# Token mixer, routed experts, convolution, linear attention and feed-forward blocks

A Trainium2 kernel in raw Bass, and a series of changes to it. Each change is traced through the code, then its result is given.

The kernel takes eight sequences in four blocks of two and runs each block through `mix` and `route`, `moe`, `moe_out`, `conv`, four `att` layers, `ffn` and `ter`. Every engine except SP has its own in-order program of generators, and `weave` interleaves their slots, so that the experts of one block run beside the body of the block before; blocks 1 and 2 are passes of a `Fori` loop. Most buffers, such as `x1_t`, `x1F`, `sumx` and the PSUM banks `gate[0]`, `gate[1]`, `up` and `ybank`, exist once and are reused by each block. `Steps` numbers the increments of a semaphore: `after` gives the count at which a named step is done and `before(blk + 1)` the count at which all steps of a block are done. Engines are ordered by waits on these counts and by the order of slots on each queue.

## The inputs

The reference program's inputs, by name, type and shape:

~~~text
L0_attn_x: float32 [8, 256, 128]
L0_attn_W_q: float32 [128, 128]
L0_attn_W_k: float32 [128, 128]
L0_attn_W_v: float32 [128, 128]
L0_ffn_Wr1: float32 [128, 64]
L0_ffn_br1: float32 [64]
L0_ffn_ln_scale: float32 [64]
L0_ffn_ln_bias: float32 [64]
L0_ffn_Wr2: float32 [64, 8]
L0_ffn_br2: float32 [8]
L0_ffn_W1: float32 [8, 128, 1024]
L0_ffn_b1: float32 [8, 1024]
L0_ffn_W2: float32 [8, 512, 128]
L0_ffn_b2: float32 [8, 128]
L1_attn_conv1_w: float32 [512, 1, 5]
L1_attn_conv1_b: float32 [512]
L1_attn_conv2_w: float32 [128, 4, 5]
L1_attn_conv2_b: float32 [128]
L1_attn_ln0_g: float32 [128]
L1_attn_ln0_b: float32 [128]
L1_attn_Wq: float32 [4, 128, 128]
L1_attn_bq: float32 [4, 128]
L1_attn_Wk: float32 [4, 128, 128]
L1_attn_bk: float32 [4, 128]
L1_attn_Wv: float32 [4, 128, 128]
L1_attn_bv: float32 [4, 128]
L1_attn_lnA_g: float32 [4, 128]
L1_attn_lnA_b: float32 [4, 128]
L1_attn_W1: float32 [128, 512]
L1_attn_b1: float32 [512]
L1_attn_W2: float32 [512, 128]
L1_attn_b2: float32 [128]
L1_attn_ln2_g: float32 [128]
L1_attn_ln2_b: float32 [128]
L1_ffn_w1_w: float32 [512, 128]
L1_ffn_w1_s: float32 [512]
L1_ffn_w2_w: float32 [512, 128]
L1_ffn_w2_s: float32 [512]
L1_ffn_h1_w: float32 [512, 512]
L1_ffn_h1_s: float32 [512]
L1_ffn_h2_w: float32 [512, 512]
L1_ffn_h2_s: float32 [512]
L1_ffn_w3_w: float32 [128, 512]
L1_ffn_w3_s: float32 [128]
~~~

## The kernel

This version passes the check below. Parts that the changes do not touch are left out, as marked.

~~~python
from contextlib import ExitStack
import numpy as np
import concourse.bass as bass
from concourse import mybir
F32 = mybir.dt.float32
F32R = mybir.dt.float32r
ALU = mybir.AluOpType
ACT = mybir.ActivationFunctionType
AX = mybir.AxisListType
P = 128
B, N, D = 8, 256, 128
SEQS = 2
H = N // P
T = SEQS * H
W = T * P
BLOCKS = B // SEQS
E, F = 8, 512
FC = F // P
R = D // 2
L = 4
HEADS = 16
HD = D // HEADS
TAPS, PAD = 5, 2
STEPS = E * FC
ROWS = {}
# ... lines 26 to 30 left out
NROWS = _at
class Steps:
    def __init__(self, sem, *steps, unit=1):
        self.sem, self.unit, self.first, self.n = sem, unit, {}, 0
        for name, count in steps:
            self.first[name] = self.n
            self.n += count
    def after(self, blk, name, k=0):
        return self.before(blk) + (self.first[name] + k + 1) * self.unit
    def before(self, blk):
        return blk * (self.n * self.unit) + 1
def norm_steps(name, tiles, affine=False):
    s = [(name + "stats", tiles), (name + "aggr", tiles), (name + "eps", 1), (name + "apply", tiles)]
    return s + ([(name + "gain", 1), (name + "shift", 1)] if affine else [])
MIX_SLOTS, ROUTE_SLOTS, CONV_SLOTS, ATT_SLOTS, FFN_SLOTS = 11, 15, 17, 13, 14
MOE_SLOTS, MOE_OUT_SLOTS, TER_SLOTS = 5 + 2 * (STEPS + 2), 5, 25
BODY_SLOTS = CONV_SLOTS + L * ATT_SLOTS + FFN_SLOTS
HEAD_SLOTS = MIX_SLOTS + ROUTE_SLOTS
def weave(*threads):
    done = [0] * len(threads)
    for r in range(max(end for _, _, _, end in threads)):
        for i, (gen, slots, first, end) in enumerate(threads):
            due = slots if r >= end - 1 else max(0, slots * (r + 1 - first) // (end - first))
            while done[i] < due:
                next(gen, None)
                done[i] += 1
    for gen, _, _, _ in threads:
        assert next(gen, "end") == "end", "a stage has more slots than it says"
def chain(*gens):
    for gen in gens:
        yield from gen
def build(nc, x_in, out, a):
    ctx = ExitStack()
    with ctx:
        def sb(name, shape, dt=F32):
            return ctx.enter_context(nc.sbuf_tensor(name, shape, dt))
        def sem(name):
            return ctx.enter_context(nc.semaphore(name))
        def bank(name):
            return ctx.enter_context(nc.psum_tensor(name, [P, 512], F32))
# ... lines 71 to 119 left out
        ROOM = 9 * 2 * P
# ... lines 121 to 132 left out
                def part(n):
                    self.at += n
                    assert self.at <= ROOM
                    return room[:, q, self.at - n:self.at]
# ... lines 137 to 159 left out
        X = 2
# ... lines 161 to 164 left out
        def col(name, k=0):
            return cols[:, ROWS[name][0] + k:ROWS[name][0] + k + 1]
        x_got = Steps(sem("x_got"), ("x", 1), unit=16)
        out_put = Steps(sem("out_put"), ("out", 1), unit=16)
        def pair(name, *steps):
            return [Steps(sem(f"{name}{q}"), *steps) for q in range(SEQS)]
        mix_pe = pair("mix_pe", ("xT", 1), ("qkv", H), ("mean", 1))
        mix_act = pair("mix_act", ("xF", 1), ("qkv", H))
        mix_vec = pair("mix_vec", ("square", 1), ("ssq", 1), ("clip", 1), ("kv", H), ("q", H), ("sum", 1), *norm_steps("", H))
        mix_pool = pair("mix_pool", ("len", 1), ("rstd", 1))
        route_pe = pair("route_pe", ("x1T", 1), ("h", 1), ("hT", 1), ("logit", 1), ("wT", 1))
# ... lines 176 to 181 left out
        conv_act = pair("conv_act", ("x2F", 1), ("gelu", 4))
        conv_vec = pair("conv_vec", ("tap1", 4 * TAPS), ("tap2", 4 * TAPS), ("c2", 1), ("sum", 1), *norm_steps("", H, True))
        conv_pool = pair("conv_pool", ("pad", 2), ("rstd", 1))
        att_pe = pair("att_pe", *[(f"{i}{s}", n) for i in range(L) for s, n in (
            ("hT", 1), ("qkv", H), ("kmean", 1), ("kv", 1), ("qT", 1), ("o", 1))])
        att_act = pair("att_act", *[(f"{i}{s}", n) for i in range(L) for s, n in (("hF", 1), ("v", H), ("qF", 1))])
        att_vec = pair("att_vec", *[s for i in range(L) for s in (
            (f"{i}swap", 2), (f"{i}den", 1), (f"{i}rot", 1), (f"{i}head", 1), (f"{i}eps6", 1),
            (f"{i}z", 1), (f"{i}kvm", 1), (f"{i}oz", 1), (f"{i}sum", 1), *norm_steps(str(i), H, True))])
        att_pool = pair("att_pool", *[(f"{i}{s}", n) for i in range(L) for s, n in (("plus", 1), ("cos", 1), ("rstd", 1))])
        ffn_pe = pair("ffn_pe", ("hT", 1), ("up", FC), ("down", 1), ("fT", 1))
        ffn_act = pair("ffn_act", ("hF", 1), ("gelu", FC), ("fF", 1))
        ffn_vec = pair("ffn_vec", ("sum", 1), *norm_steps("i", H, True), ("sum2", 1), *norm_steps("o", H))
        ffn_pool = pair("ffn_pool", ("irstd", 1), ("orstd", 1))
        moe_wB = Steps(sem("moe_wB"), ("wB", E))
# ... lines 197 to 200 left out
        moe_pool = Steps(sem("moe_pool"), ("gw", STEPS), ("rstd", 1))
        moe_vec = Steps(sem("moe_vec"), ("wB", E // 2), ("p", STEPS), ("sum", 1), *norm_steps("", T))
        ter_pe = Steps(sem("ter_pe"), ("x3T", 1), ("gu", FC), ("h1", FC), ("h2", FC), ("w3", 1), ("yT", 1))
        ter_act = Steps(sem("ter_act"), ("x3F", 1), ("silu", FC), ("h1", FC), ("h2", FC), ("yF", 1))
        ter_vec = Steps(sem("ter_vec"), ("h", FC), ("sum", 1), *norm_steps("", T))
        ter_pool = Steps(sem("ter_pool"), ("rstd", 1))
        def begin(eng, *counts):
            for c in counts:
                eng.sem_inc(c.sem, 1)
        begun = sem("begun")
        passed = sem("passed")
        early = sem("early")
# ... lines 213 to 217 left out
        def row(v):
            return v.rearrange("(a n) -> a n", a=1).partition_broadcast(P)
        def rows_of(name):
            at, n = ROWS[name]
            return rows[at:at + n, :]
# ... lines 223 to 247 left out
        def chunked(at, c):
            return raw[:, at:at + F * (c if c == FC else 1)].rearrange("p (c i) -> p c i", c=c)
        loads = [[(raw[:, w * F:(w + 1) * F].rearrange("p (c i) -> p c i", c=FC if w < 2 else 1), f"L1_ffn_w{w + 1}_w")
                  for w in range(3)],
                 [(raw[:, 3 * F:3 * F + FC * F].rearrange("p (c i) -> p c i", c=FC), "L1_ffn_h1_w")],
# ... lines 253 to 261 left out
        TERNARY_SLOTS = len(groups) + 1
        def wait_apart(eng, s, value):
            eng.wait_ge(s, value)
            eng.sem_inc(passed, 1)
        def norm_stats(dve, steps, blk, name, src, thread, eps):
            st, mv, ve, _ = stat[thread]
            s, n = steps.sem, src.shape[1]
            for t in range(n):
                nc.vector.bn_stats(st[:, t, :], src[:, t, :]).then_inc(s, 1)
            wait_apart(dve, s, steps.after(blk, name + "stats", n - 1))
            for t in range(n):
                nc.vector.bn_aggr(mv[:, t, :], st[:, t, :]).then_inc(s, 1)
            dve.wait_ge(s, steps.after(blk, name + "aggr", n - 1))
            nc.vector.tensor_scalar(ve[:, 0:n], mv[:, 0:n, 1], eps, None, ALU.add).then_inc(s, 1)
        def norm_power(pool, steps, blk, name, vec, thread, n):
            _, _, ve, rs = stat[thread]
            pool.wait_ge(vec.sem, vec.after(blk, name + "eps"))
            nc.gpsimd.tensor_tensor(rs[:, 0:n], ve[:, 0:n], minus_half[:, 0:n], ALU.pow).then_inc(steps.sem, 1)
        def norm_apply(dve, steps, blk, name, src, dst, thread, power, affine=None):
            _, mv, _, rs = stat[thread]
            s, n = steps.sem, src.shape[1]
            dve.wait_ge(power.sem, power.after(blk, name + "rstd"))
            for t in range(n):
                nc.vector.tensor_scalar(dst[:, t, :], src[:, t, :], mv[:, t, 0:1], rs[:, t:t + 1],
                                        ALU.subtract, ALU.mult).then_inc(s, 1)
            if affine is not None:
                gain, shift = (v.unsqueeze(1).to_broadcast(list(dst.shape)) for v in affine)
                dve.wait_ge(s, steps.after(blk, name + "apply", n - 1))
                nc.vector.tensor_tensor(dst, dst, gain, ALU.mult).then_inc(s, 1)
                dve.wait_ge(s, steps.after(blk, name + "gain"))
                nc.vector.tensor_tensor(dst, dst, shift, ALU.add).then_inc(s, 1)
        def turn(src, bank):
            for t in range(src.shape[1]):
                mm = nc.tensor.transpose(bank[0:src.shape[2], t * P:(t + 1) * P], src[:, t, :], ident[:])
            return mm
        def turn_back(srcF, bank):
            for t in range(srcF.shape[1] // P):
                mm = nc.tensor.transpose(bank[:, t * P:(t + 1) * P], srcF[:, t * P:(t + 1) * P], ident[:])
            return mm
        def tok(bank, tiles):
            return bank[:, 0:tiles * D].rearrange("p (t d) -> p t d", t=tiles)
        class Pe:
            @staticmethod
            def setup(pe):
                pe.wait_ge(early, 16 * len(early_loads))
                for i in range(3):
                    mm = nc.tensor.transpose(gate[0][:, i * P:(i + 1) * P], wqkv0_raw[:, i, :], ident[:])
                mm.then_inc(set_pe, 1)
                nc.tensor.transpose(gate[1][:, 0:NROWS], rows[0:NROWS, :], ident[0:NROWS, 0:NROWS]).then_inc(set_pe, 1)
            @staticmethod
            def ternary(pe):
                banks = [up, ab[0][0]]
                for n, (r, starts, _) in enumerate(groups):
                    pe.wait_ge(staged[r], 16 * len(loads[r]))
                    if n >= 2:
                        pe.wait_ge(set_act, 2 + n - 1)
                    for c, at in enumerate(starts):
                        mm = nc.tensor.transpose(ab[n % 2][1][:, c * P:(c + 1) * P], raw[:, at:at + P], ident[:])
                    mm.then_inc(set_pe, 1)
                    yield
                yield
            @staticmethod
            def mix(pe, blk, y):
                m, act, vec = mix_pe[y.q], mix_act[y.q], mix_vec[y.q]
                pe.wait_ge(x_got.sem, x_got.after(blk, "x"))
                pe.wait_ge(ffn_vec[y.q].sem, ffn_vec[y.q].before(blk - 1 if not isinstance(blk, int) else max(blk - 1, 0)))
                turn(x_t[:, y.ts, :], y.a).then_inc(m.sem, 1)
                yield
# ... lines 330 to 376 left out
            def conv(pe, blk, y):
                m, vec = conv_pe[y.q], conv_vec[y.q]
                pe.wait_ge(moe_vec.sem, moe_vec.after(blk, "apply", T - 1))
                turn(x2_t[:, y.ts, :], y.a).then_inc(m.sem, 1)
                yield
                for _ in range(12):
                    yield
                pe.wait_ge(vec.sem, vec.after(blk, "c2"))
                turn_back(y.c2[:, 0], y.a).then_inc(m.sem, 1)
                yield
                for _ in range(3):
                    yield
            @staticmethod
            def att(pe, blk, y, i):
                m, act, vec, pool = att_pe[y.q], att_act[y.q], att_vec[y.q], att_pool[y.q]
                if i == 0:
                    pe.wait_ge(conv_vec[y.q].sem, conv_vec[y.q].after(blk, "shift"))
                else:
                    pe.wait_ge(vec.sem, vec.after(blk, f"{i - 1}shift"))
                turn(y.h_t, y.a).then_inc(m.sem, 1)
                yield
                yield
                pe.wait_ge(later, 16 * len(later_loads))
                pe.wait_ge(begun, SETUP_STEPS)
                pe.wait_ge(act.sem, act.after(blk, f"{i}hF"))
                for t in range(H):
                    bank = (y.b, y.a)[t]
                    nc.tensor.matmul(bank[:, 0:3 * D], y.hF[:, t * P:(t + 1) * P], a_w[:, i, :], start=True, stop=False)
                    nc.tensor.matmul(bank[:, 0:3 * D], a_sel[:, i:i + 1].to_broadcast([32 + L, P]), a_bs[:],
                                     start=False, stop=True).then_inc(m.sem, 1)
                yield
# ... lines 408 to 431 left out
            def ffn(pe, blk, y):
                m, act = ffn_pe[y.q], ffn_act[y.q]
                pe.wait_ge(att_vec[y.q].sem, att_vec[y.q].before(blk + 1))
                turn(y.h_t, y.a).then_inc(m.sem, 1)
                yield
                yield
                for j in range(FC):
                    pe.wait_ge(act.sem, act.after(blk, "hF") if j < 2 else act.after(blk, "gelu", j - 2))
                    nc.tensor.matmul((y.b, y.a)[j % 2][:, 0:N], f_w1[:, j * P:(j + 1) * P], y.hF, start=True, stop=True).then_inc(m.sem, 1)
                    if j % 2:
# ... lines 442 to 454 left out
            @staticmethod
            def moe(pe, blk):
                for q in range(SEQS):
                    pe.wait_ge(route_act[q].sem, route_act[q].after(blk, "wT"))
                pe.wait_ge(set_act, 2)
                for e in range(E):
                    if e >= 2:
                        emptied = moe_act if e % 2 == 0 else moe_vec
                        pe.wait_ge(emptied.sem, emptied.after(blk, "wB", e // 2 - 1))
                    else:
                        pe.wait_ge(ter_act.sem, ter_act.before(blk - 1 if not isinstance(blk, int) else max(blk - 1, 0)))
                    nc.tensor.matmul(gate[e % 2][:], ident[0:E, e:e + 1].to_broadcast([E, P]), wT[:],
                                     start=True, stop=True).then_inc(moe_wB.sem, 1)
                    if e % 2:
                        yield
                yield
                for s in range(STEPS + 2):
                    if s < STEPS:
                        e, j = divmod(s, FC)
                        if j == 0:
                            if isinstance(blk, int) and blk == 0:
                                pe.wait_ge(e_got[e], 32)
                        if s >= 2:
                            pe.wait_ge(moe_act.sem, moe_act.after(blk, "gelu", s - 2))
                        else:
                            last = (moe_act, moe_vec)[s]
                            pe.wait_ge(last.sem, last.after(blk, "wB", E // 2 - 1))
                        nc.tensor.matmul(gate[s % 2][:], e_w1[:, e, F + j * P:F + (j + 1) * P], x1F[:],
                                         start=True, stop=True).then_inc(moe_gate.sem, 1)
                    if s == 0:
                        nc.tensor.matmul(ybank[:], e_b2[:], wT[:], start=True, stop=False)
                    if s >= 2:
                        r = s - 2
                        pe.wait_ge(moe_vec.sem, moe_vec.after(blk, "p", r))
                        nc.tensor.matmul(ybank[:], e_w2[:, r // FC, r % FC, :], p[:, r % 2, :],
                                         start=False, stop=(r == STEPS - 1)).then_inc(moe_y.sem, 1)
                    if 1 <= s <= STEPS:
                        e, j = divmod(s - 1, FC)
                        if s >= 2:
                            pe.wait_ge(moe_vec.sem, moe_vec.after(blk, "p", s - 2))
                        nc.tensor.matmul(up[:], e_w1[:, e, j * P:(j + 1) * P], x1F[:],
                                         start=True, stop=True).then_inc(moe_up.sem, 1)
                    yield
                    yield
            @staticmethod
            def moe_out(pe, blk):
                yield
                pe.wait_ge(moe_act.sem, moe_act.after(blk, "yF"))
                turn_back(yF, gate[0]).then_inc(moe_y.sem, 1)
                yield
                for _ in range(3):
                    yield
            @staticmethod
            def ter(pe, blk, done):
                m, act, vec = ter_pe, ter_act, ter_vec
                for q in range(SEQS):
                    pe.wait_ge(ffn_vec[q].sem, ffn_vec[q].before(blk + 1))
                turn(x3_t, gate[1]).then_inc(m.sem, 1)
                yield
                yield
                pe.wait_ge(moe_vec.sem, moe_vec.after(done, "sum"))
                pe.wait_ge(act.sem, act.after(blk, "x3F"))
                for c in range(FC):
                    if c >= 2:
                        pe.wait_ge(act.sem, act.after(blk, "silu", c - 2))
                        pe.wait_ge(vec.sem, vec.after(blk, "h", c - 2))
                    nc.tensor.matmul(gate[c % 2][:], t_w12[:, 0, c * P:(c + 1) * P], x3F, start=True, stop=True)
                    nc.tensor.matmul((up, ybank)[c % 2][:], t_w12[:, 1, c * P:(c + 1) * P], x3F,
                                     start=True, stop=True).then_inc(m.sem, 1)
                    yield
                yield
                for w, (src, name) in enumerate(((tA, "h1"), (tB, "h2"))):
                    for c in range(FC):
                        before = act.after(blk, ("silu", "h1")[w], FC - 2 + c) if c < 2 else act.after(blk, name, c - 2)
                        pe.wait_ge(act.sem, before)
                        for k in range(FC):
                            if c == 0 and w == 0:
                                pe.wait_ge(vec.sem, vec.after(blk, "h", k))
                            elif c == 0:
                                pe.wait_ge(act.sem, act.after(blk, "h1", k))
                            mm = nc.tensor.matmul(gate[c % 2][:], t_h[:, w, k, c * P:(c + 1) * P], src[:, k, :],
                                                  start=(k == 0), stop=(k == FC - 1))
                        mm.then_inc(m.sem, 1)
                        yield
                for k in range(FC):
                    pe.wait_ge(act.sem, act.after(blk, "h2", k))
                    mm = nc.tensor.matmul(ybank[:], t_w3[:, k, :], tA[:, k, :], start=(k == 0), stop=(k == FC - 1))
                mm.then_inc(m.sem, 1)
                yield
                yield
                pe.wait_ge(act.sem, act.after(blk, "yF"))
                turn_back(tyF, up).then_inc(m.sem, 1)
                yield
                for _ in range(6):
                    yield
        class Act:
            @staticmethod
            def setup(act):
                act.wait_ge(set_pe, 1)
                nc.scalar.copy(wqkv0[:], gate[0][:, 0:3 * D]).then_inc(set_act, 1)
                act.wait_ge(set_pe, 2)
                nc.scalar.copy(cols[:], gate[1][:, 0:NROWS]).then_inc(set_act, 1)
            @staticmethod
            def ternary(act):
                yield
                for n, (_, _, dst) in enumerate(groups):
                    act.wait_ge(set_pe, 2 + n + 1)
                    nc.scalar.copy(dst, ab[n % 2][1][:]).then_inc(set_act, 1)
                    yield
# ... lines 564 to 660 left out
            @staticmethod
            def moe(act, blk):
                yield
                for k in range(E // 2):
                    act.wait_ge(moe_wB.sem, moe_wB.after(blk, "wB", 2 * k))
                    nc.scalar.copy(wB[:, 2 * k, :], gate[0][:]).then_inc(moe_act.sem, 1)
                    yield
                for s in range(STEPS + 2):
                    yield
                    if s < STEPS:
                        e, j = divmod(s, FC)
                        act.wait_ge(moe_gate.sem, moe_gate.after(blk, "gate", s))
                        if s >= 2:
                            act.wait_ge(moe_pool.sem, moe_pool.after(blk, "gw", s - 2))
                        nc.scalar.activation(g[:, s % 2, :], gate[s % 2][:], ACT.Gelu_apprx_tanh,
                                             bias=col("e_b1", e * 2 * FC + FC + j)).then_inc(moe_act.sem, 1)
                    yield
            @staticmethod
            def moe_out(act, blk):
                act.wait_ge(moe_y.sem, moe_y.after(blk, "y", STEPS - 1))
                nc.scalar.copy(yF, ybank[:]).then_inc(moe_act.sem, 1)
                yield
                for _ in range(4):
                    yield
            @staticmethod
            def ter(act, blk, done):
                m, pe, vec = ter_act, ter_pe, ter_vec
                yield
                act.wait_ge(pe.sem, pe.after(blk, "x3T"))
                nc.scalar.copy(x3F, gate[1][:]).then_inc(m.sem, 1)
                yield
                yield
                for c in range(FC):
                    act.wait_ge(pe.sem, pe.after(blk, "gu", c))
                    if c >= 2:
                        act.wait_ge(vec.sem, vec.after(blk, "h", c - 2))
                    nc.scalar.activation(u[:, c % 2, :], gate[c % 2][:], ACT.Silu, scale=col("w1_s", c)).then_inc(m.sem, 1)
                    yield
                yield
                for name, scale, dst in (("h1", "h1_s", tB), ("h2", "h2_s", tA)):
                    for c in range(FC):
                        act.wait_ge(pe.sem, pe.after(blk, name, c))
                        nc.scalar.activation(dst[:, c, :], gate[c % 2][:], ACT.Gelu, scale=col(scale, c)).then_inc(m.sem, 1)
                        yield
                act.wait_ge(pe.sem, pe.after(blk, "w3"))
                nc.scalar.activation(tyF, ybank[:], ACT.Identity, scale=col("w3_s")).then_inc(m.sem, 1)
                yield
                for _ in range(7):
                    yield
        SETUP_STEPS = 9
        class Vec:
            @staticmethod
            def setup(dve):
                nc.vector.memset(minus_half[:], -0.5).then_inc(begun, 1)
                nc.vector.memset(x2F[:], 0.0).then_inc(begun, 1)
                nc.vector.memset(a_bs[:].bitcast(F32), 0.0).then_inc(begun, 1)
                nc.vector.memset(a_sel[:].bitcast(F32), 0.0).then_inc(begun, 1)
                dve.wait_ge(early, 16 * len(early_loads))
                dve.wait_ge(begun, 4)
                for at in (0, 32):
                    nc.vector.tensor_copy(a_bs[at:at + L, :], a_b[at:at + L, :]).then_inc(begun, 1)
                    nc.vector.tensor_copy(a_sel[at:at + L, :], ident[at:at + L, at:at + L]).then_inc(begun, 1)
                dve.wait_ge(begun, 8)
                nc.vector.tensor_tensor(a_bs[32:32 + L, :], a_b[32:32 + L, :], a_bs[32:32 + L, :].bitcast(F32),
                                        ALU.subtract).then_inc(begun, 1)
            @staticmethod
            def mix(dve, blk, y):
                m = mix_vec[y.q]
                s = m.sem
                for _ in range(4):
                    yield
                qk0 = y.qkv[:, :, 0:2, :]
                dve.wait_ge(mix_act[y.q].sem, mix_act[y.q].after(blk, "qkv", H - 1))
                nc.vector.tensor_tensor(y.sq, qk0, qk0, ALU.mult).then_inc(s, 1)
                dve.wait_ge(s, m.after(blk, "square"))
                nc.vector.tensor_reduce(y.ssq[:], y.sq, AX.X, ALU.add).then_inc(s, 1)
                dve.wait_ge(s, m.after(blk, "ssq"))
                nc.vector.tensor_scalar(y.ssq[:], y.ssq[:], 1e-24, None, ALU.max).then_inc(s, 1)
                yield
                yield
                dve.wait_ge(mix_pool[y.q].sem, mix_pool[y.q].after(blk, "len"))
                for t in range(H):
                    nc.vector.scalar_tensor_tensor(out=y.kvt[:, t, :], in0=y.qkv[:, t, 1, :], scalar=y.rn[:, t, 1:2],
                                                   in1=y.qkv[:, t, 2, :], op0=ALU.mult, op1=ALU.mult).then_inc(s, 1)
                yield
                yield
                dve.wait_ge(mix_pe[y.q].sem, mix_pe[y.q].after(blk, "mean"))
                for t in range(H):
                    nc.vector.scalar_tensor_tensor(out=sum_t[:, y.q, t, :], in0=y.qkv[:, t, 0, :], scalar=y.rn[:, t, 0:1],
                                                   in1=y.b[:, 0:D], op0=ALU.mult, op1=ALU.mult).then_inc(s, 1)
                dve.wait_ge(s, m.after(blk, "q", H - 1))
                nc.vector.tensor_tensor(sum_t[:, y.q], sum_t[:, y.q], x_t[:, y.ts, :], ALU.add).then_inc(s, 1)
                dve.wait_ge(s, m.after(blk, "sum"))
                norm_stats(dve, m, blk, "", sum_t[:, y.q], y.q, 1e-5)
                yield
                yield
                if not (isinstance(blk, int) and blk == 0):
                    dve.wait_ge(moe_vec.sem, moe_vec.after(blk - 1, "sum"))
                norm_apply(dve, m, blk, "", sum_t[:, y.q], x1_t[:, y.ts, :], y.q, mix_pool[y.q])
                yield
            @staticmethod
            def route(dve, blk, y):
                m, pe = route_vec[y.q], route_pe[y.q]
                s = m.sem
                def after(name):
                    dve.wait_ge(s, m.after(blk, name))
                for _ in range(3):
                    yield
                dve.wait_ge(pe.sem, pe.after(blk, "h"))
                nc.vector.tensor_tensor(y.hr, y.b[:, 0:H * R].rearrange("p (t d) -> p t d", t=H),
                                        br1[:].unsqueeze(1).to_broadcast([P, H, R]), ALU.add).then_inc(s, 1)
                after("h")
                norm_stats(dve, m, blk, "", y.hr, y.q, 1e-6)
                yield
                yield
                norm_apply(dve, m, blk, "", y.hr, y.hr, y.q, route_pool[y.q], (r_g[:], r_b[:]))
# ... lines 777 to 811 left out
            def conv(dve, blk, y):
# ... lines 813 to 818 left out
                for k in range(TAPS):
                    for j in range(4):
                        src, w = x2F[:, y.q, k:k + N], c1_w[:, j, k:k + 1]
                        if k == 0:
                            nc.vector.tensor_scalar(y.c1[:, j], src, w, None, ALU.mult).then_inc(s, 1)
                        else:
                            dve.wait_ge(s, m.after(blk, "tap1", 4 * (k - 1) + j))
                            nc.vector.scalar_tensor_tensor(out=y.c1[:, j], in0=src, scalar=w, in1=y.c1[:, j],
# ... lines 827 to 829 left out
                for j in range(4):
                    dve.wait_ge(conv_act[y.q].sem, conv_act[y.q].after(blk, "gelu", j))
                    for k in range(TAPS):
# ... lines 833 to 836 left out
                        elif n == 1:
                            nc.vector.tensor_scalar(y.c2[:, 1], src, w, None, ALU.mult).then_inc(s, 1)
                        else:
                            dve.wait_ge(s, m.after(blk, "tap2", n - 2))
                            nc.vector.scalar_tensor_tensor(out=y.c2[:, n % 2], in0=src, scalar=w, in1=y.c2[:, n % 2],
# ... lines 842 to 848 left out
                nc.vector.tensor_tensor(sum_t[:, y.q], tok(y.a, H), x2_t[:, y.ts, :], ALU.add).then_inc(s, 1)
                dve.wait_ge(s, m.after(blk, "sum"))
                norm_stats(dve, m, blk, "", sum_t[:, y.q], y.q, 1e-12)
                yield
# ... lines 853 to 856 left out
            def att(dve, blk, y, i):
                m, pe, pool = att_vec[y.q], att_pe[y.q], att_pool[y.q]
                s = m.sem
                def after(name, k=0):
                    dve.wait_ge(s, m.after(blk, f"{i}{name}", k))
# ... lines 862 to 878 left out
                yield
                after("head")
                nc.vector.tensor_scalar(y.z[:], y.z[:], 1e-6, None, ALU.add).then_inc(s, 1)
                after("eps6")
# ... lines 883 to 893 left out
                nc.vector.tensor_tensor(sum_t[:, y.q], sum_t[:, y.q], y.h_t, ALU.add).then_inc(s, 1)
                after("sum")
                norm_stats(dve, m, blk, str(i), sum_t[:, y.q], y.q, 1e-12)
                yield
# ... lines 898 to 901 left out
            def ffn(dve, blk, y):
# ... lines 903 to 907 left out
                nc.vector.tensor_tensor(sum_t[:, y.q], tok(y.a, H), y.h_t, ALU.add).then_inc(s, 1)
                dve.wait_ge(s, m.after(blk, "sum"))
                norm_stats(dve, m, blk, "i", sum_t[:, y.q], y.q, 1e-12)
                yield
# ... lines 912 to 921 left out
            @staticmethod
            def moe(dve, blk):
                yield
                for k in range(E // 2):
                    dve.wait_ge(moe_wB.sem, moe_wB.after(blk, "wB", 2 * k + 1))
                    nc.vector.tensor_copy(wB[:, 2 * k + 1, :], gate[1][:]).then_inc(moe_vec.sem, 1)
                    yield
                for s in range(STEPS + 2):
                    yield
                    if 1 <= s <= STEPS:
                        r = s - 1
                        e, j = divmod(r, FC)
                        dve.wait_ge(moe_up.sem, moe_up.after(blk, "up", r))
                        dve.wait_ge(moe_pool.sem, moe_pool.after(blk, "gw", r))
                        if r >= 2:
                            dve.wait_ge(moe_y.sem, moe_y.after(blk, "y", r - 2))
                        nc.vector.scalar_tensor_tensor(out=p[:, r % 2, :], in0=up[:], scalar=col("e_b1", e * 2 * FC + j),
                                                       in1=gw[:, r % 2, :], op0=ALU.add, op1=ALU.mult).then_inc(moe_vec.sem, 1)
                    yield
            @staticmethod
            def moe_out(dve, blk):
                s = moe_vec.sem
                yield
                yield
                dve.wait_ge(moe_y.sem, moe_y.after(blk, "yT"))
                nc.vector.tensor_tensor(sumx[:], tok(gate[0], T), x1_t[:], ALU.add).then_inc(s, 1)
                dve.wait_ge(s, moe_vec.after(blk, "sum"))
                norm_stats(dve, moe_vec, blk, "", sumx, X, 1e-5)
                yield
                yield
                norm_apply(dve, moe_vec, blk, "", sumx, x2_t, X, moe_pool)
                yield
            @staticmethod
            def ter(dve, blk, done):
                s = ter_vec.sem
                for _ in range(4):
                    yield
                for c in range(FC):
                    dve.wait_ge(ter_pe.sem, ter_pe.after(blk, "gu", c))
                    dve.wait_ge(ter_act.sem, ter_act.after(blk, "silu", c))
                    nc.vector.scalar_tensor_tensor(out=tA[:, c, :], in0=(up, ybank)[c % 2][:], scalar=col("w2_s", c),
                                                   in1=u[:, c % 2, :], op0=ALU.mult, op1=ALU.mult).then_inc(s, 1)
                    yield
                for _ in range(2 * FC + 4):
                    yield
                dve.wait_ge(ter_pe.sem, ter_pe.after(blk, "yT"))
                dve.wait_ge(moe_vec.sem, moe_vec.before(done + 1))
                nc.vector.tensor_tensor(sumx[:], tok(up, T), x3_t[:], ALU.add).then_inc(s, 1)
                dve.wait_ge(s, ter_vec.after(blk, "sum"))
                norm_stats(dve, ter_vec, blk, "", sumx, X, 1e-5)
                yield
                yield
                dve.wait_ge(out_put.sem, out_put.before(blk))
                norm_apply(dve, ter_vec, blk, "", sumx, o_t, X, ter_pool)
                yield
        class Pool:
            @staticmethod
            def mix(pool, blk, y):
                m = mix_pool[y.q]
                for _ in range(5):
                    yield
                pool.wait_ge(begun, 1)
                pool.wait_ge(mix_vec[y.q].sem, mix_vec[y.q].after(blk, "clip"))
                nc.gpsimd.tensor_tensor(y.rn[:].rearrange("p t c -> p (t c)"), y.ssq[:].rearrange("p t c -> p (t c)"),
                                        minus_half[:, 0:2 * H], ALU.pow).then_inc(m.sem, 1)
# ... lines 987 to 993 left out
            def route(pool, blk, y):
                for _ in range(4):
                    yield
                norm_power(pool, route_pool[y.q], blk, "", route_vec[y.q], y.q, H)
                for _ in range(11):
                    yield
            @staticmethod
            def conv(pool, blk, y):
                m = conv_pool[y.q]
                wait_apart(pool, conv_pe[y.q].sem, conv_pe[y.q].after(blk, "x2T"))
                for side in range(2):
                    at = side * (PAD + N)
                    nc.gpsimd.memset(y.c1F[:, :, at:at + PAD], 0.0).then_inc(m.sem, 1)
                yield
                for _ in range(14):
                    yield
                norm_power(pool, m, blk, "", conv_vec[y.q], y.q, H)
                yield
                yield
# ... lines 1013 to 1029 left out
            def ffn(pool, blk, y):
                for _ in range(10):
                    yield
                norm_power(pool, ffn_pool[y.q], blk, "i", ffn_vec[y.q], y.q, H)
                yield
                yield
                norm_power(pool, ffn_pool[y.q], blk, "o", ffn_vec[y.q], y.q, H)
                yield
                yield
            @staticmethod
            def moe(pool, blk):
                for _ in range(5):
                    yield
                pool.wait_ge(moe_vec.sem, moe_vec.after(blk, "wB", E // 2 - 1))
                for s in range(STEPS + 2):
                    if 1 <= s <= STEPS:
                        r = s - 1
                        pool.wait_ge(moe_act.sem, moe_act.after(blk, "gelu", r))
                        if r >= 2:
                            pool.wait_ge(moe_vec.sem, moe_vec.after(blk, "p", r - 2))
                        nc.gpsimd.tensor_tensor(gw[:, r % 2, :], g[:, r % 2, :], wB[:, r // FC, :],
                                                ALU.mult).then_inc(moe_pool.sem, 1)
                    yield
                    yield
            @staticmethod
            def moe_out(pool, blk):
                for _ in range(3):
                    yield
                norm_power(pool, moe_pool, blk, "", moe_vec, X, T)
                yield
                yield
            @staticmethod
            def ter(pool, blk, done):
                for _ in range(22):
                    yield
                norm_power(pool, ter_pool, blk, "", ter_vec, X, T)
                for _ in range(3):
                    yield
        def head(e, eng, blk, first, end):
            return [(chain(e.mix(eng, blk, y), e.route(eng, blk, y)), HEAD_SLOTS, first + y.q * LAG, end - (1 - y.q) * LAG)
                    for y in seqs]
        def body(e, eng, blk, first, end):
            return [(chain(e.conv(eng, blk, y), *[e.att(eng, blk, y, i) for i in range(L)], e.ffn(eng, blk, y)), BODY_SLOTS,
                     first + y.q * LAG, end - (1 - y.q) * LAG) for y in seqs]
        LAG = 3
        def run(e, eng, start, between, finish):
            start()
            weave(*head(e, eng, 0, 0, HEAD_SLOTS + LAG))
            extra = [(between(), TERNARY_SLOTS, 0, MOE_SLOTS)] if between else []
            weave((e.moe(eng, 0), MOE_SLOTS, 0, MOE_SLOTS), *extra)
            weave((e.moe_out(eng, 0), MOE_OUT_SLOTS, 0, MOE_OUT_SLOTS), *head(e, eng, 1, 0, HEAD_SLOTS + LAG))
            def steady(blk, with_head):
                rounds = max(MOE_SLOTS, BODY_SLOTS + LAG)
                weave((e.moe(eng, blk), MOE_SLOTS, 0, rounds), *body(e, eng, blk - 1, 0, rounds))
                rounds = MOE_OUT_SLOTS + TER_SLOTS
                weave((chain(e.moe_out(eng, blk), e.ter(eng, blk - 1, blk)), rounds, 0, rounds),
                      *(head(e, eng, blk + 1, 0, rounds) if with_head else []))
            with eng.Fori(1, BLOCKS - 1) as blk:
                steady(blk, True)
            steady(BLOCKS - 1, False)
            weave(*body(e, eng, BLOCKS - 1, 0, BODY_SLOTS + LAG))
            weave((e.ter(eng, BLOCKS - 1, BLOCKS - 1), TER_SLOTS, 0, TER_SLOTS))
            finish()
        def nothing():
            pass
        @block.sync
        def _(sp):
            begin(sp, x_got, out_put)
            def load_x(blk):
                for q in range(SEQS):
                    sp.wait_ge(mix_vec[q].sem, mix_vec[q].before(blk))
                sp.dma_start(x_t[:], x_in[bass.ds(blk * W, W), :].rearrange("(t p) d -> p t d", p=P)).then_inc(x_got.sem, 16)
            def put(blk):
                sp.wait_ge(ter_vec.sem, ter_vec.before(blk + 1))
                sp.dma_start(out[bass.ds(blk * W, W), :].rearrange("(t p) d -> p t d", p=P), o_t[:]).then_inc(out_put.sem, 16)
            load_x(0)
            for dst, src in early_loads:
                sp.dma_start(dst, src).then_inc(early, 16)
            for dst, src in later_loads:
                sp.dma_start(dst, src).then_inc(later, 16)
            for q in range(SEQS):
                sp.wait_ge(route_act[q].sem, route_act[q].before(1))
            for r in range(3):
                if r == 2:
# ... lines 1114 to 1116 left out
            load_x(1)
            with sp.Fori(1, BLOCKS - 1) as blk:
                load_x(blk + 1)
                put(blk - 1)
            put(BLOCKS - 2)
            put(BLOCKS - 1)
            sp.wait_ge(out_put.sem, out_put.before(BLOCKS))
        @block.tensor
        def _(pe):
            begin(pe, *mix_pe, *route_pe, *conv_pe, *att_pe, *ffn_pe, moe_wB, moe_gate, moe_up, moe_y, ter_pe)
            run(Pe, pe, lambda: Pe.setup(pe), lambda: Pe.ternary(pe), nothing)
        @block.scalar
        def _(act):
            begin(act, *mix_act, *route_act, *conv_act, *att_act, *ffn_act, moe_act, ter_act)
            for e in range(E):
                act.dma_start(e_w1[:, e, :], a["L0_ffn_W1"][e]).then_inc(e_got[e], 16)
                act.dma_start(e_w2[:, e, :, :], a["L0_ffn_W2"][e].rearrange("(c p) d -> p c d", p=P)).then_inc(e_got[e], 16)
            run(Act, act, lambda: Act.setup(act), lambda: Act.ternary(act), nothing)
        @block.vector
        def _(dve):
            begin(dve, *mix_vec, *route_vec, *conv_vec, *att_vec, *ffn_vec, moe_vec, ter_vec)
            run(Vec, dve, lambda: Vec.setup(dve), None, nothing)
        @block.gpsimd
        def _(pool):
            begin(pool, *mix_pool, *route_pool, *conv_pool, *att_pool, *ffn_pool, moe_pool, ter_pool)
            run(Pool, pool, nothing, None, nothing)
_INS = ["L0_attn_x", "L0_attn_W_q", "L0_attn_W_k", "L0_attn_W_v", "L0_ffn_Wr1", "L0_ffn_br1", "L0_ffn_ln_scale",
# ... lines 1144 to 1149 left out
def constants():
# ... lines 1151 to 1154 left out
    tiles = lambda m: np.ascontiguousarray(m.reshape(N // P, P, D).transpose(1, 0, 2)).astype(f)
    head = np.arange(D) // HD
    e = np.arange(E)
    return {
        "c_ident": np.eye(P, dtype=f),
        "c_mean_of": np.full((P, P), 1.0 / N, f),
        "c_headmask": np.where(head[:, None] == head[None, :], f(1.0 / N), f(0)).astype(f),
        "c_cos": tiles(np.cos(freqs)),
        "c_sin": tiles(np.sin(freqs) * sign),
        "c_earlier": np.broadcast_to((e[None, :] < e[:, None]).astype(f), (P, E, E)).copy(),
    }
def kernel(**inputs):
# ... lines 1167 to 1170 left out
    for name, value in {**{n: inputs[n] for n in _INS}, **constants()}.items():
        v = np.ascontiguousarray(value)
        arrays[f"in_{name}_dram"] = v
        aps[name] = nc.dram_tensor(f"in_{name}_dram", v.shape, mybir.dt.from_np(v.dtype), kind="ExternalInput").ap()
    out = nc.dram_tensor("out_0_dram", (B, N, D), F32, kind="ExternalOutput").ap()
# ... lines 1176 to 1179 left out
~~~

## The check

Each version is built for the chip and then run in the instruction-level simulator with its race detector on. The run must end, and the outputs must be finite and agree with the reference within bounds. A version can fail by a data race (a PSUM bank conflict among them), a semaphore race, a deadlock, NaN or inf, wrong values, a read of memory that it has not written, or a refusal by the build. The simulator fills memory that was never written with NaN and refuses most reads of bytes that still belong to an earlier tile.

## Change 1, to the kernel above

~~~diff
--- before.py
+++ after.py
@@ -512,7 +512,6 @@
                 turn(x3_t, gate[1]).then_inc(m.sem, 1)
                 yield
                 yield
-                pe.wait_ge(moe_vec.sem, moe_vec.after(done, "sum"))
                 pe.wait_ge(act.sem, act.after(blk, "x3F"))
                 for c in range(FC):
                     if c >= 2:
~~~

The change removes from `Pe.ter` the wait on `moe_vec` for the `sum` step of `done`, which stood before the first matmuls into `gate[0]`. Two things are to be checked: whether `Vec.moe_out` has finished reading `gate[0]` before `Pe.ter` writes it, and whether `Act.moe_out` has finished copying `ybank` before `Pe.ter` writes it.

`turn_back(yF, gate[0])` in `Pe.moe_out` counts `yT`, and `Vec.moe_out` then reads `tok(gate[0], T)`: 4 × 128 = 512 fp32 columns on 128 partitions, a whole bank. `Pe.ter` follows in the same chain. At `c` = 0 it writes `gate[c % 2][:]`, which is `gate[0]`, behind two waits: `ffn_vec[q].before(blk + 1)` and `act.after(blk, "x3F")`. The waits under `if c >= 2:` do not apply. DVE issues the `ffn_vec` steps in the `body` weave, ahead of the sum. `x3F` on ACT waits for `x3T`, which is PE's own step. In `steady(BLOCKS - 1, False)` no head is woven in, so no further wait stands between. Nothing ties PE to the DVE sum.

`Act.moe_out` copies `ybank` as `yF`, and `Pe.moe_out` waits for `moe_act.after(blk, "yF")` before its transpose. `ybank` is therefore free when `Pe.ter` starts.

The write of `gate[0]` can meet the DVE read. The Trainium skill's page "PSUM — Partial Sum Buffer" states that the hardware does not arbitrate such a pair and the read can return wrong data. This is a data race.

Verdict: it fails with a data race.

Result: the version failed with a data race.

~~~text
PsumBankConflict: PSUM bank conflict (core 0): PE WRITE(gate0) and the earlier DVE READ(gate0) both use PSUM bank 0, partitions 0-31, and nothing orders them: the earlier instruction is DVE instruction #538 and engine PE is only synchronized with DVE instructions through #537. Two engines may not access one 2048-byte PSUM bank within the same 32-partition quadrant at the same time, reads included and whether or not their bytes overlap (here partitions 0-127 on DVE and 0-127 on PE): the bank is one single-ported RAM per partition and the hardware does not arbitrate. On trn2 the NEFF runs to completion and NRT reports TRAINIUM_NC_ERROR_TYPE_PSUM_COLLISION (NRT_EXEC_COMPLETED_WITH_ERR, code 1004), a colliding read can return corrupted data and a colliding Activation or DVE write is mostly dropped; measured for every pairing of a PE write, an Activation read or write and a DVE read or write in one block, clean across quadrants and across banks. Order the two with a semaphore wait, or put them on different banks. (neuron-cc's scheduler fences such pairs, in a pass concourse does not run; Tile serializes the accesses to each PSUM bank.)
[cut]
~~~

## Change 2, to the kernel above

~~~diff
--- before.py
+++ after.py
@@ -754,8 +754,6 @@
                 norm_stats(dve, m, blk, "", sum_t[:, y.q], y.q, 1e-5)
                 yield
                 yield
-                if not (isinstance(blk, int) and blk == 0):
-                    dve.wait_ge(moe_vec.sem, moe_vec.after(blk - 1, "sum"))
                 norm_apply(dve, m, blk, "", sum_t[:, y.q], x1_t[:, y.ts, :], y.q, mix_pool[y.q])
                 yield
             @staticmethod
~~~

The change removes from `Vec.mix` the wait on `moe_vec` for the previous block's `sum` step, which stood before `norm_apply` writes `x1_t`. Two things are to be checked: whether the `sum` in `Vec.moe_out` reads the old `x1_t` before `Vec.mix` overwrites it, and whether every other engine's read of the old `x1_t` is over by then.

The `sum` in `Vec.moe_out` reads `x1_t[:]`, and the next line there, `dve.wait_ge(s, moe_vec.after(blk, "sum"))`, makes DVE itself wait for its completion. Both stand in the third slot of `moe_out`, round 2 of its weave. `norm_apply` into `x1_t` is slot 11 of the next block's head. In the weave with `e.moe_out(eng, 0)`, head 0 takes one slot a round, so slot 11 is round 10, and round 13 for the second sequence. In `steady`, 26 slots spread over 27 rounds put it in rounds 11 and 14. DVE, one in-order program, has thus waited for the sum before it overwrites `x1_t`.

PE's step on the old tensor is `x1T`, listed in `route_pe` before `h`. `Vec.route` of the previous block waits for `pe.after(blk, "h")`, which is 5·blk + 3 and needs both increments. That wait lies in an earlier weave, with `moe` in between, so PE's read is over. The expert matmuls read `x1F[:]`, another tensor. Both places hold.

Verdict: it passes the check.

Result: the version passed the check.

## Change 3, on top of change 2

~~~diff
--- before.py
+++ after.py
@@ -714,13 +714,12 @@
                 nc.vector.memset(minus_half[:], -0.5).then_inc(begun, 1)
                 nc.vector.memset(x2F[:], 0.0).then_inc(begun, 1)
                 nc.vector.memset(a_bs[:].bitcast(F32), 0.0).then_inc(begun, 1)
-                nc.vector.memset(a_sel[:].bitcast(F32), 0.0).then_inc(begun, 1)
                 dve.wait_ge(early, 16 * len(early_loads))
-                dve.wait_ge(begun, 4)
+                dve.wait_ge(begun, 3)
                 for at in (0, 32):
                     nc.vector.tensor_copy(a_bs[at:at + L, :], a_b[at:at + L, :]).then_inc(begun, 1)
                     nc.vector.tensor_copy(a_sel[at:at + L, :], ident[at:at + L, at:at + L]).then_inc(begun, 1)
-                dve.wait_ge(begun, 8)
+                dve.wait_ge(begun, 7)
                 nc.vector.tensor_tensor(a_bs[32:32 + L, :], a_b[32:32 + L, :], a_bs[32:32 + L, :].bitcast(F32),
                                         ALU.subtract).then_inc(begun, 1)
             @staticmethod
~~~

The change removes the memset of `a_sel` from `Vec.setup` and lowers the two waits on `begun` there by one. Two things are to be checked: whether every row of `a_sel` that the matmul in `Pe.att` reads has been written, and whether `begun` reaches the `SETUP_STEPS` for which `Pe.att` waits.

The matmul in `Pe.att` takes `a_sel[:, i:i+1].to_broadcast([32 + L, P])`, which is 36 rows. The two copies left in `Vec.setup` write rows 0 to 3 and 32 to 35, so 28 rows stay unwritten. This is a fault, but the matmul stands behind `pe.wait_ge(begun, SETUP_STEPS)`, so that wait is met first.

`Vec.setup` now adds 3 for its memsets, 4 for its copies and 1 for the subtract: 8. Its own waits for 3 and 7 are satisfied, and it ends. `SETUP_STEPS` is still 9. PE reaches the wait in the first `att` of block 0, inside the first pass of the loop, with `begun` at 8 and every increment of the setup spent.

PE's woven `moe` thread sits on the same queue, so the remaining `up` matmuls are never issued, and DVE stops in `Vec.moe` at its wait on `moe_up`. `Vec.ter` lies in a later weave behind that point. SP's `put(0)` needs `ter_vec.before(1)`, 18 + 1 = 19, and only `begin` has added 1. No engine can move: a deadlock.

Verdict: it deadlocks.

Result: the version deadlocked.

~~~text
DeadlockException: Deadlock detected!
simulate(): machine quiescent with 7 timeline(s) still parked — deadlock:
  The program has branches, so an instruction said to be still to come may never run.
  Core 0: PE is stuck at I-7529 (FusedRegOps, just before kernel.py:404): begun (Sem153) is 8 and must be >= 9. Everything found on this core that adds to it has run; DVE I-3541 (TensorTensor, kernel.py:723) is the last in program order.
  Core 0: ACT is stuck at I-2648 (Activation, kernel.py:631): att_pe0 (Sem126) is 2 and must be >= 3. PE I-686 (Matmult, kernel.py:295) adds 1 on each pass of its loop, and PE is stuck in that loop at I-7529; 83 more instructions would add to it.
[cut]
~~~

## Change 4, to the kernel above

~~~diff
--- before.py
+++ after.py
@@ -965,7 +965,6 @@
                 for _ in range(2 * FC + 4):
                     yield
                 dve.wait_ge(ter_pe.sem, ter_pe.after(blk, "yT"))
-                dve.wait_ge(moe_vec.sem, moe_vec.before(done + 1))
                 nc.vector.tensor_tensor(sumx[:], tok(up, T), x3_t[:], ALU.add).then_inc(s, 1)
                 dve.wait_ge(s, ter_vec.after(blk, "sum"))
                 norm_stats(dve, ter_vec, blk, "", sumx, X, 1e-5)
~~~

The change removes from `Vec.ter` the wait for all `moe_vec` steps of `done`, which stood before the write of `sumx`. Two things are to be checked: whether `norm_apply` in `Vec.moe_out` has read `sumx` before `Vec.ter` overwrites it, and whether it has read its statistics in `stat[X]` before `Vec.ter` and `Pool.ter` overwrite them.

`norm_apply` in `Vec.moe_out` reads `sumx` with four `tensor_scalar` instructions in slot 5 of its chain. `Vec.ter` follows on DVE, and its write of `sumx` is slot 21 of `ter`, behind four `h` instructions and the wait for `ter_pe.after(blk, "yT")`. PE issues `yT` only after its `h1` matmuls, which wait for `vec.after(blk, "h", k)` with `k` 0 to 3, so those DVE instructions are complete by then. They stand behind `norm_apply` in DVE's queue, which the Trainium skill's page "PSUM — Partial Sum Buffer" calls strict FIFO. The old `sumx` has been read.

`stat[X]` holds `st`, `mv`, `ve` and `rs`. `Vec.ter` rewrites the first three in `norm_stats`, after the new sum and so after the same `norm_apply`. `Pool.moe_out` has finished reading the old `ve`, since `norm_apply` waited for `moe_pool`'s `rstd`. `Pool.ter` rewrites `rs` behind `vec.after(blk, name + "eps")`, a `Vec.ter` step further down the DVE queue than the old reads of `mv` and `rs`. Both places hold.

Verdict: it passes the check.

Result: the version passed the check.
